# A change to a kernel

A Trainium2 kernel in raw Bass. Each change is traced through the code before it is run; then its result is given, and at the end why.

## The inputs

From the reference program:

~~~python
kernel_name = 'mk_lm_tower_d1_tok_ids256_r4_ca94a4'
~~~

The reference program's inputs, by name, type and shape:

~~~text
x: int32 [2, 1024]
L0_tok_embedding: float32 [32000, 64]
L0_tok_gates: float32 [32000]
L0_attn_ln_g: float32 [64]
L0_attn_ln_b: float32 [64]
L0_attn_w1: float32 [64, 64]
L0_attn_b1: float32 [64]
L0_attn_w2: float32 [64, 64]
L0_attn_b2: float32 [64]
L0_attn_w3: float32 [64, 64]
L0_attn_b3: float32 [64]
L0_attn_down_w: float32 [64, 128]
L0_attn_down_b: float32 [64]
L0_attn_hconv_w: float32 [64, 64, 3]
L0_attn_hconv_b: float32 [64]
L0_attn_f_inproj: float32 [2, 256, 64]
L0_attn_f_convw: float32 [2, 128, 4]
L0_attn_f_convb: float32 [2, 128]
L0_attn_f_xproj: float32 [2, 36, 128]
L0_attn_f_dtw: float32 [2, 128, 4]
L0_attn_f_dtb: float32 [2, 128]
L0_attn_f_Alog: float32 [2, 128, 16]
L0_attn_f_D: float32 [2, 128]
L0_attn_f_outw: float32 [2, 64, 128]
L0_attn_f_rms: float32 [2, 64]
L0_attn_b_inproj: float32 [2, 256, 64]
L0_attn_b_convw: float32 [2, 128, 4]
L0_attn_b_convb: float32 [2, 128]
L0_attn_b_xproj: float32 [2, 36, 128]
L0_attn_b_dtw: float32 [2, 128, 4]
L0_attn_b_dtb: float32 [2, 128]
L0_attn_b_Alog: float32 [2, 128, 16]
L0_attn_b_D: float32 [2, 128]
L0_attn_b_outw: float32 [2, 64, 128]
L0_attn_b_rms: float32 [2, 64]
L0_ffn_gate_w: float32 [64, 64]
L0_ffn_lattice_weights: float32 [64, 64, 64]
L0_ffn_out_w: float32 [64, 64]
L0_ffn_out_b: float32 [64]
L0_ffn_ln_g: float32 [64]
L0_ffn_ln_b: float32 [64]
~~~

## The kernel

This version passes the check below. Parts that the changes do not touch are left out, as marked.

~~~python
from contextlib import ExitStack
import concourse.bass as bass
from concourse import mybir
F32 = mybir.dt.float32
F32R = mybir.dt.float32r
I32 = mybir.dt.int32
U32 = mybir.dt.uint32
ALU = mybir.AluOpType
ACT = mybir.ActivationFunctionType
AX_X = mybir.AxisListType.X
P = 128
V, D = 32000, 64
NB, T = 2, 1024
J = T // P
NC = NB * J
HALF = NC // 2 * D
DI, NS, TAPS, RANK = 128, 16, 4, 4
GR = P // NS
NG = DI // GR
H = 512
BLOCKS = 4
STEPS = 2 * NG
E, TOPK = 64, 6
ES, DS = 16, 8
NE, ND = E // ES, D // DS
NZ = NB * NE * ND
EPS = 1e-5
GATE_L = 1e9
BIG = 3.0e38
LOG_MOST = 80.0
WX, WZ, CW, XB, XC, X4, DTW = 0, 128, 256, 512, 640, 768, 896
RMS, CONVB, DTB, WPACK = 1024, 1025, 1026, 1027
RES = NG + 1
IDN, SUM, ONE, IOTA, CEPS, C1, CPACK = 0, 128, 256, 384, 448, 449, 450
SEL, SELE, SPACK = 0, 1024, 1536
W1, W2, W3, DOWN, GATEW, OUTW, HCONV = 0, 64, 128, 192, 256, 320, 384
LNG, LNB, B1, HB, MPACK = 576, 577, 578, 579, 580
R_B2, R_DOWNB, R_LNG, R_LNB, R_B3, R_OUTB, R_FG, R_FB = range(8)
DA_RING, U_RING, DTA_RING, HC_RING, H_RING = 2, 3, 8, 8, 8
AHEAD = 4
LEAD = {5: 1, 6: 2, 7: 2, 8: 1, 15: 1, 16: 2, 17: 2, 18: 1}
CUT = 9
CLOSE = 7
PER_BLOCK = 25
ARENA = 34000
ZRING = 6
END = 12
OPEN, OPEN_LAG = 18, 6
OPEN_AT, OPEN_LATE = {11: 12, 15: 13, 16: 14, 18: 15}, {5: 16, 6: 17}
K_BC_SLOT = 23
K_XI, K_Z, K_DT, K_DP, K_MS, K_BC = range(6)
def group_of(k):
    return (k % 4) * 4 + k // 4
def step_no(unit, s):
    return 2 * STEPS * unit[0] + STEPS * unit[1] + s
def unit_no(unit):
    return 2 * unit[0] + unit[1]
def prep_no(unit, kind, k=0):
    i, b = unit
    if kind == K_MS:
        if isinstance(i, int) and unit == (0, 0):
            return k + 1
        i, b = (i, 0) if b else (i - 1, 1)
    first = 0 if b else 1
    at = {K_XI: 2 * k, K_Z: 2 * k + 1, K_DT: 4, K_DP: 4 + first + k, K_MS: 6 + first + k,
          K_BC: 8 + first + k}[kind]
    if isinstance(i, int) and (i, b) == (BLOCKS - 1, 1) and kind == K_BC:
        at -= 2
    return 2 + PER_BLOCK * i + 13 * b + at + 1
def x_at(i, b):
    return (NB * (i % 2) + b) * T
def x_no(slot, b, half):
    return 4 * slot + 2 * b + half + 1
def factor_steps(cur, nxt, s):
    def until(x):
        return x + AHEAD + LEAD.get(x, 0)
    first = until(s - 1) + 1 if s > -AHEAD else 0
    return [(u, t % STEPS) for t in range(first, until(s) + 1) for u in ((cur if t < STEPS else nxt),) if u is not None]
def run_slots(loop, slot, prepare, normalise, opening, close):
    for k in range(OPEN):
        opening(0, k)
        if k >= OPEN_LAG:
            opening(1, k - OPEN_LAG)
    for s in range(CUT, STEPS):
        normalise((0, 0), s)
        if s in OPEN_AT:
            opening(1, OPEN_AT[s])
    for s in range(STEPS):
        prepare((0, 0), s)
        if s in OPEN_LATE:
            opening(1, OPEN_LATE[s])
        if s == K_BC_SLOT - 1:
            for m in range(CUT, STEPS):
                normalise((0, 1), m)
    for s in range(-AHEAD, CUT):
        slot((0, 0), None, (0, 1), s)
        if s >= 0:
            prepare((0, 1), s)
    def rest_of_block(i, last):
        for s in range(CUT, STEPS):
            slot((i, 0), None, (i, 1), s)
            prepare((i, 1), s)
            if not last:
                normalise((i + 1, 0), s)
        for s in range(STEPS):
            slot((i, 1), (i, 0), None if last else (i + 1, 0), s)
            if not last:
                prepare((i + 1, 0), s)
                if s >= CUT:
                    normalise((i + 1, 1), s)
            elif s >= CLOSE:
                close(0, s - CLOSE)
        for s in range(CUT):
            slot(None if last else (i + 1, 0), (i, 1), None if last else (i + 1, 1), s)
            if not last:
                prepare((i + 1, 1), s)
            else:
                close(0, s + STEPS - CLOSE)
    with loop(0, BLOCKS - 1) as i:
        rest_of_block(i, False)
    rest_of_block(BLOCKS - 1, True)
def tower_kernel(nc, ids, table, wpack, outw, res, consts, spack, mpack, rows, lattice, out):
    with ExitStack() as ctx:
        def sb(name, shape, dt=F32):
            return ctx.enter_context(nc.sbuf_tensor(name, shape, dt))
        def sem(name):
            return ctx.enter_context(nc.semaphore(name))
# ... lines 128 to 130 left out
        bank = [ctx.enter_context(nc.psum_tensor(f"bank{i}", [P, H], F32)) for i in range(8)]
        da_bank, u_bank, y_bank, p_bank = bank[0:2], bank[2:5], bank[5:7], bank[7]
        cst = sb("cst", [P, CPACK])
        mix = sb("mix", [P, MPACK])
# ... lines 135 to 157 left out
        def cut(n):
            place[0] += n
            assert place[0] <= 45600
            return arena[:, place[0] - n:place[0]]
        xs = cut(2 * NB * T)
        after_xs = place[0]
        xn2 = cut(T + 4)
        scr_a, scr_b, scr_c, scr_r = cut(T), cut(T), cut(T), cut(T)
        dl, uu = cut(T), cut(T)
        xi, sz, brep, crep = [cut(T)], [cut(T)], [cut(T)], [cut(T)]
# ... lines 168 to 178 left out
        feat_t, x1p = cut(NB * T), cut(NB * (T + 2))
# ... lines 180 to 193 left out
        def tiles(ap, w=D):
            return ap.rearrange("p (c d) -> p c d", d=w)
        def stat(n):
            return small[:, n * NC:(n + 1) * NC]
        def tok_of(b):
            return tiles(tok, D + 1)[:, b * J:(b + 1) * J, :]
        def row_of(n, tiles_=NC):
            return row[:, n * D:(n + 1) * D].unsqueeze(1).to_broadcast([P, tiles_, D])
        def stat_of(b, n):
            return small[:, n * NC + b * J:n * NC + (b + 1) * J]
        def of_tile(ap):
            return ap.unsqueeze(2).to_broadcast([P, J, D])
        def halves(ap):
            return [ap[:, 0:HALF], ap[:, HALF:2 * HALF]]
# ... lines 208 to 212 left out
        idx_step, hard_step = sem("idx_step"), sem("hard_step")
        gathered = [sem(f"gathered{b}") for b in range(NB)]
        tanh_done, h_done = sem("tanh_done"), sem("h_done")
        ln_step, ln_square, ln_rstd, ln_log = ([sem(f"{n}{b}") for b in range(NB)]
                                               for n in ("ln_step", "ln_square", "ln_rstd", "ln_log"))
        xl_turned, xl_kept, x1_made, x1_kept = sem("xl_turned"), sem("xl_kept"), sem("x1_made"), sem("x1_kept")
        x1_zero, x2_made, x2_kept, conv_made = sem("x1_zero"), sem("x2_made"), sem("x2_kept"), sem("conv_made")
        a_capped, a_exp, a_neg, a_copied, a_fetched, xn_zero = sem("a_capped"), sem("a_exp"), sem("a_neg"), sem("a_copied"), sem("a_fetched"), sem("xn_zero")
        x_ready, x_squared, r_ready = sem("x_ready"), sem("x_squared"), sem("r_ready")
        xn_ready, w_scaled, xi_ready, z_ready = sem("xn_ready"), sem("w_scaled"), sem("xi_ready"), sem("z_ready")
        prep_mm, prep_read = sem("prep_mm"), sem("prep_read")
        dt_abs, dt_exp, dt_log, dt_made, u_made, hi_made, lo_made = (sem(n) for n in (
            "dt_abs", "dt_exp", "dt_log", "dt_made", "u_made", "hi_made", "lo_made"))
# ... lines 226 to 238 left out
        NZB = NZ // NB
        CLOSING = {0: (0, 1), 2: (2, 3), 3: (4, 5), 4: (6, 7), 8: (8, 9), 9: (10, 11), 10: (12,), 11: (13,),
                   13: (14, 15, 17), 15: (18, 19), 19: (20, 21), 20: (22,), 23: (23, 24), 25: (25,), 26: (26, 27),
                   28: (28, 29, 30), 29: (31,), 31: (32,)}
        ENDING = {1: (0, 1), 2: (3,), 4: (4, 5, 6), 6: (7, 8), 10: (9,), 11: (10, 11)}
# ... lines 244 to 263 left out
        SPREAD_AT = {0: [(0, 0), (0, NE), (0, NE + 1), (0, NE + 2)], 5: [], 6: [(0, 1)], 14: [(0, 2)], 21: [(0, 3)],
# ... lines 265 to 269 left out
        SPREADS = [part for m in sorted(SPREAD_AT) for part in SPREAD_AT[m]]
        REP_BANKS = 5
        def factors(m):
            b, n = divmod(m, NZB)
            ei, di = divmod(n, ND)
            after = max(SPREADS.index((b, NE + di)), SPREADS.index((b, ei))) + 1
            return xrep[di], srep[ei], 2 * after
        def products_until(eng, m):
            if sum(k < m for k in dve_z):
                eng.wait_ge(z_dve, sum(k < m for k in dve_z))
            if sum(k < m for k in pool_z):
                eng.wait_ge(z_pool, sum(k < m for k in pool_z))
        def second_bank(b, k):
            return bank[5] if b or k > 16 else bank[6]
        block = ctx.enter_context(nc.Block())
        @block.sync
        def _(sp):
            sp.dma_start(idx_i[:, :], ids.rearrange("b (p j) -> p b j", j=J)).then_inc(ids_in, 16)
            sp.dma_start(cst[:, :], consts).then_inc(cst_in, 16)
            sp.dma_start(mix[:, :], mpack).then_inc(mix_in, 16)
            sp.dma_start(row[:, :], rows).then_inc(row_in, 16)
            sp.dma_start(reside[:, :], res).then_inc(res_in, 16)
            sp.dma_start(sel_raw, spack).then_inc(sel_in, 16)
            sp.dma_start(wraw[:, :], wpack[0:P, :]).then_inc(w_in, 16)
            sp.dma_start(out_w[:, :], outw[0:P, :]).then_inc(outw_in, 16)
            def shift(unit):
                sp.wait_ge(xn_ready, unit_no(unit) + 1)
                sp.dma_start(xn2[D:2 * D, 2:2 + T], xn2[0:D, 3:3 + T]).then_inc(shifted, 16)
            def stack_up(unit, which):
                for k, (part, made, moved) in enumerate(((hi, hi_made, hi_moved), (lo, lo_made, lo_moved))):
                    sp.wait_ge(made, 2 * unit_no(unit) + which + 1)
                    for side in range(2):
                        cols = slice((2 * which + side) * T, (2 * which + side + 1) * T)
                        sp.dma_start(stack[unit[1]][k * D:(k + 1) * D, cols].bitcast(F32),
                                     part[side * D:(side + 1) * D, :].bitcast(F32)).then_inc(moved, 16)
            def moves(unit, after):
                stack_up(unit, 0)
                stack_up(unit, 1)
                if after is not None:
                    shift(after)
            shift((0, 0))
            moves((0, 0), (0, 1))
            with sp.Fori(0, BLOCKS - 1) as i:
                moves((i, 1), (i + 1, 0))
                sp.wait_ge(prep_read, prep_no((i, 1), K_BC, 3))
                sp.dma_start(wraw[:, :], wpack[bass.ds(i * P + P, P), :]).then_inc(w_in, 16)
                moves((i + 1, 0), (i + 1, 1))
                sp.wait_ge(out_mm, 4 * i + 4)
                sp.dma_start(out_w[:, :], outw[bass.ds(i * P + P, P), :]).then_inc(outw_in, 16)
            moves((BLOCKS - 1, 1), None)
            sp.wait_ge(lo_moved, 64 * 2 * BLOCKS)
            sp.wait_ge(hi_moved, 64 * 2 * BLOCKS)
            sp.wait_ge(prep_read, prep_no((BLOCKS - 1, 1), K_BC, 3))
            sp.wait_ge(yz_done, 4 * BLOCKS - 2)
            sp.dma_start(lat, lattice).then_inc(lat_in, 16)
            for b in range(NB):
                sp.wait_ge(out_ready, b + 1)
                sp.dma_start(out[b].rearrange("(p j) d -> p (j d)", j=J), c_mean[b]).then_inc(stored, 16)
            sp.wait_ge(stored, 32)
        @block.gpsimd
        def _(pool):
            pool.wait_ge(idx_step, 5)
            for c in range(NC):
                nc.gpsimd.indirect_dma_start(
                    tok[:, c * (D + 1):(c + 1) * (D + 1)], None, table[:, :],
                    bass.IndirectOffsetOnAxis(ap=idx_u[:, c:c + 1], axis=0)).then_inc(gathered[c // J], 16)
            def slot(cur, prev, nxt, s):
                unit, t = (cur, s - 1) if s >= 1 else (prev, STEPS - 1)
                if s < 0 or unit is None:
                    return
                b, half = unit[1], t // NG
                n = step_no(unit, t)
                pool.wait_ge(scan_done, n + 1)
                if not (isinstance(n, int) and n < HC_RING):
                    pool.wait_ge(hc_summed, n + 1 - HC_RING)
                nc.gpsimd.tensor_tensor(hcr[t % HC_RING], hst[t % H_RING], crep[b][:, half * H:(half + 1) * H],
                                        ALU.mult).then_inc(hc_done, 1)
            def normalise(unit, s):
                i, b = unit
                w = unit_no(unit)
                if s == 23:
                    pool.wait_ge(r_ready, w + 1)
                    if not isinstance(i, int) or w > 0:
                        last = (i, 0) if b else (i - 1, 1)
                        pool.wait_ge(prep_read, prep_no(last, K_Z, 1))
                    nc.gpsimd.tensor_tensor(xn2[0:D, 3:3 + T], xs[0:D, bass.ds(x_at(i, b), T)],
                                            scr_r[0:D, :], ALU.mult).then_inc(xn_ready, 1)
            def prepare(unit, s):
                b, w = unit[1], unit_no(unit)
                if s == 18:
                    pool.wait_ge(dt_log, w + 1)
                    nc.gpsimd.tensor_tensor(dl, dl, scr_c, ALU.add).then_inc(dt_made, 1)
                if s == 20:
                    pool.wait_ge(dt_made, w + 1)
                    nc.gpsimd.tensor_tensor(uu, dl, xi[b], ALU.mult).then_inc(u_made, 1)
            run_slots(pool.Fori, slot, prepare, normalise, lambda b, k: None, lambda b, k: None)
            for m in pool_z:
                x, scores, after = factors(m)
                pool.wait_ge(rep_kept, after)
                if m >= ZRING:
                    pool.wait_ge(z_used, m + 1 - ZRING)
                nc.gpsimd.tensor_tensor(zring[m % ZRING], x, scores, ALU.mult).then_inc(z_pool, 1)
        @block.scalar
        def _(act):
            eps, one = cst[:, CEPS:CEPS + 1], cst[:, C1:C1 + 1]
            def deviation(n, b):
                act.wait_ge(ln_step[b], 5 * n + 4)
                nc.scalar.activation(stat_of(b, 1), stat_of(b, 0), ACT.Ln, bias=eps, scale=1.0 / D) \
                    .then_inc(ln_log[b], 1)
                act.wait_ge(ln_log[b], n + 1)
                nc.scalar.activation(stat_of(b, 2), stat_of(b, 1), ACT.Exp, scale=-0.5).then_inc(ln_rstd[b], 1)
            def square(n, b, src, sq):
                act.wait_ge(ln_step[b], 5 * n + 3)
                nc.scalar.activation(sq, src, ACT.Square).then_inc(ln_square[b], 1)
# ... lines 384 to 390 left out
            nc.scalar.copy(a_cur[:, :], neg_a[:, 0:NG]).then_inc(a_copied, 1)
            def opening(b, k):
                if k == 0:
                    act.wait_ge(gathered[b], 16 * J)
                    nc.scalar.activation(stat_of(b, 3), tok_of(b)[:, :, D], ACT.Tanh).then_inc(tanh_done, 1)
                if k in (3, 8):
                    square((k - 3) // 5, b, o_a[b], o_b[b])
                if k in (5, 10):
                    deviation((k - 5) // 5, b)
                if k == 13:
                    for half in range(2):
                        q = 2 * b + half
                        act.wait_ge(xl_turned, q + 1)
                        nc.scalar.activation(feat_t[0:D, q * H:(q + 1) * H], bank[half][0:D, :], ACT.Identity,
                                             bias=mix[0:D, LNB:LNB + 1], scale=mix[0:D, LNG:LNG + 1]) \
                            .then_inc(xl_kept, 1)
                if k == 15:
                    x1_v = x1p[0:D, b * (T + 2) + 1:b * (T + 2) + 1 + T].rearrange("p (t j) -> p j t", j=J)
                    for half in range(2):
                        act.wait_ge(x1_made, 2 * b + half + 1)
                        nc.scalar.activation(x1_v[:, 4 * half:4 * half + 4, :],
                                             bank[2 + half][0:D, :].rearrange("p (j t) -> p j t", j=4),
                                             ACT.Identity, bias=mix[0:D, B1:B1 + 1]).then_inc(x1_kept, 1)
            def normalise(unit, s):
                i, b = unit
                w = unit_no(unit)
                if s == 10:
                    act.wait_ge(x_ready, x_no(i, b, 1))
                    if not isinstance(i, int) or w > 0:
                        act.wait_ge(xn_ready, w)
                    nc.scalar.activation(scr_r[0:D, :], xs[0:D, bass.ds(x_at(i, b), T)], ACT.Square) \
                        .then_inc(x_squared, 1)
                if s == 17:
                    for half, src in enumerate((p_bank, y_bank[1])):
                        act.wait_ge(prep_mm, prep_no(unit, K_MS, half))
                        nc.scalar.activation(scr_r[0:D, half * H:(half + 1) * H], src[0:D, :], ACT.Ln,
                                             bias=eps[0:D, :]).then_inc(prep_read, 1)
                    act.wait_ge(prep_read, prep_no(unit, K_MS, 1))
                    nc.scalar.activation(scr_r[0:D, :], scr_r[0:D, :], ACT.Exp, scale=-0.5).then_inc(r_ready, 1)
            def prepare(unit, s):
                i, b = unit
                w = unit_no(unit)
                later = not (isinstance(i, int) and w < 2)
                if s == 2:
                    act.wait_ge(prep_mm, prep_no(unit, K_XI, 0))
                    nc.scalar.activation(xi[b][:, 0:H], p_bank[:, :], ACT.Identity,
                                         bias=wraw[:, CONVB:CONVB + 1]).then_inc(prep_read, 1)
                if s == 3:
                    act.wait_ge(prep_mm, prep_no(unit, K_Z, 0))
                    nc.scalar.copy(sz[b][:, 0:H], y_bank[0][:, :]).then_inc(prep_read, 1)
                if s == 5:
                    if later:
                        act.wait_ge(yz_done, 2 * w - 2)
                    act.wait_ge(prep_mm, prep_no(unit, K_XI, 1))
                    nc.scalar.activation(xi[b][:, H:2 * H], p_bank[:, :], ACT.Identity,
                                         bias=wraw[:, CONVB:CONVB + 1]).then_inc(prep_read, 1)
                    act.wait_ge(prep_mm, prep_no(unit, K_Z, 1))
                    nc.scalar.copy(sz[b][:, H:2 * H], y_bank[0][:, :]).then_inc(prep_read, 1)
                if s == 7:
                    if b == 0:
                        act.wait_ge(prep_mm, prep_no(unit, K_DT))
                        nc.scalar.copy(w_dt[:, :], p_bank[:, 0:DI]).then_inc(prep_read, 1)
                    act.wait_ge(prep_read, prep_no(unit, K_Z, 1))
                    nc.scalar.activation(xi[b], xi[b], ACT.Silu).then_inc(xi_ready, 1)
                    nc.scalar.activation(sz[b], sz[b], ACT.Silu).then_inc(z_ready, 1)
                if s == 8 and b == 0 and not isinstance(i, int):
                    nc.scalar.copy(a_next[:, :], neg_a[:, bass.ds(i * NG, NG)]).then_inc(a_fetched, 1)
                if s in (12, 13):
                    half = s - 12
                    src = (p_bank, y_bank[1])[half]
                    act.wait_ge(prep_mm, prep_no(unit, K_DP, half))
                    nc.scalar.activation(scr_a[:, half * H:(half + 1) * H], src[:, :], ACT.Abs,
                                         bias=wraw[:, DTB:DTB + 1]).then_inc(dt_abs, 1)
                    nc.scalar.activation(dl[:, half * H:(half + 1) * H], src[:, :], ACT.Relu,
                                         bias=wraw[:, DTB:DTB + 1]).then_inc(prep_read, 1)
                if s == 14:
                    act.wait_ge(dt_abs, 2 * w + 2)
                    nc.scalar.activation(scr_b[:, :], scr_a[:, :], ACT.Exp, scale=-1.0).then_inc(dt_exp, 1)
                if s == 17:
                    act.wait_ge(dt_exp, w + 1)
                    nc.scalar.activation(scr_c[:, :], scr_b[:, :], ACT.Ln, bias=one).then_inc(dt_log, 1)
                if s in (21, 25):
                    k = (s - 21) // 4
                    act.wait_ge(u_made if k else dt_made, w + 1)
                    if k or not (isinstance(i, int) and w == 0):
                        act.wait_ge(hi_moved, 64 * w + 32 * k)
                        act.wait_ge(lo_made, 2 * w + k)
                    nc.scalar.copy(hi[:, :], uu if k else dl).then_inc(hi_made, 1)
                if s in (24, 26):
                    half = (s - 24) // 2
                    for k, (dst, src) in enumerate(((brep[b], p_bank), (crep[b], y_bank[0]))):
                        act.wait_ge(prep_mm, prep_no(unit, K_BC, 2 * half + k))
                        nc.scalar.copy(dst[:, half * H:(half + 1) * H], src[:, :]).then_inc(prep_read, 1)
# ... lines 484 to 498 left out
            def slot(cur, prev, nxt, s):
                for unit, t in factor_steps(cur, nxt, s):
                    factor(unit, t)
# ... lines 502 to 532 left out
            def end(b, k):
                if k == 1:
                    act.wait_ge(z_used, NZB * (b + 1))
                    nc.scalar.copy(c_feat[b][:, 0:H], bank[6 + b][:, :]).then_inc(lat_kept, 1)
                if k == 6:
                    square(4, b, c_a[b], c_b[b])
                if k == 8:
                    deviation(4, b)
# ... lines 541 to 559 left out
        def _(dve):
            def centre(n, b, src, cen):
                nc.vector.tensor_reduce(stat_of(b, 4), tiles(src), AX_X, ALU.add).then_inc(ln_step[b], 1)
                dve.wait_ge(ln_step[b], 5 * n + 1)
                nc.vector.tensor_scalar(stat_of(b, 5), stat_of(b, 4), -1.0 / D, None, ALU.mult).then_inc(ln_step[b], 1)
                dve.wait_ge(ln_step[b], 5 * n + 2)
                nc.vector.tensor_tensor(tiles(cen), tiles(src), of_tile(stat_of(b, 5)), ALU.add).then_inc(ln_step[b], 1)
            def sum_squares(n, b, sq):
                dve.wait_ge(ln_square[b], n + 1)
                nc.vector.tensor_reduce(stat_of(b, 0), tiles(sq), AX_X, ALU.add).then_inc(ln_step[b], 1)
            def scale(n, b, cen, dst):
                dve.wait_ge(ln_rstd[b], n + 1)
                nc.vector.tensor_tensor(tiles(dst), tiles(cen), of_tile(stat_of(b, 2)), ALU.mult).then_inc(ln_step[b], 1)
# ... lines 573 to 581 left out
            nc.vector.tensor_copy(idx_u[:, :], idx_g[:, :]).then_inc(idx_step, 1)
            nc.vector.memset(xn2[:, :], 0.0).then_inc(xn_zero, 1)
            nc.vector.memset(x1p[:, :], 0.0).then_inc(x1_zero, 1)
            dve.wait_ge(res_in, 16)
            nc.vector.tensor_scalar(alog[:, :].rearrange("p (i g) -> p i g", g=NG),
                                    reside[:, :].rearrange("p (i g) -> p i g", g=RES)[:, :, 0:NG],
                                    LOG_MOST, None, ALU.min).then_inc(a_capped, 1)
            dve.wait_ge(a_exp, 1)
            nc.vector.tensor_scalar(neg_a[:, :], alog[:, :], -1.0, None, ALU.mult).then_inc(a_neg, 1)
            def opening(b, k):
                mine = slice(b * J * D, (b + 1) * J * D)
                g, whole, k0 = tok_of(b)[:, :, D], whole_i[:, b * J:(b + 1) * J], 9 * b
                if k == 0:
# ... lines 595 to 608 left out
                    nc.vector.scalar_tensor_tensor(stat_of(b, 7), stat_of(b, 6), 0.0, stat_of(b, 6), ALU.is_lt,
                                                   ALU.add).then_inc(hard_step, 1)
                    dve.wait_ge(hard_step, k0 + 6)
                    dve.wait_ge(tanh_done, b + 1)
                    nc.vector.scalar_tensor_tensor(stat_of(b, 8), stat_of(b, 7), 1.0 / GATE_L, stat_of(b, 3),
                                                   ALU.mult, ALU.mult).then_inc(hard_step, 1)
                    dve.wait_ge(cst_in, 16)
                    nc.vector.tensor_tensor(tiles(o_a[b]), cst[:, IOTA:IOTA + D].unsqueeze(1).to_broadcast([P, J, D]),
# ... lines 617 to 631 left out
                if k == 7:
                    dve.wait_ge(ln_step[b], 5)
                    centre(1, b, hn[:, mine], o_a[b])
                if k == 11:
                    scale(1, b, o_a[b], o_b[b])
                if k == 15:
                    dve.wait_ge(row_in, 16)
                    dve.wait_ge(x2_made, b + 1)
                    nc.vector.tensor_tensor(tiles(x2[:, mine]), tiles(bank[4][:, :]), row_of(R_B2, J), ALU.add) \
                        .then_inc(x2_kept, 1)
                if k == 17:
                    for half in range(2):
                        q = 2 * b + half
                        dve.wait_ge(conv_made, q + 1)
                        nc.vector.tensor_scalar(xs[0:D, q * H:(q + 1) * H], bank[half][0:D, :],
                                                mix[0:D, HB:HB + 1], None, ALU.add).then_inc(x_ready, 1)
                    dve.wait_ge(x_ready, 2 * b + 2)
                    back = nc.vector.tensor_copy(xs[0:D, (NB + b) * T:(NB + b + 1) * T],
# ... lines 650 to 652 left out
            def prepare(unit, s):
                i, b = unit
                w = unit_no(unit)
                if s == 0 and b == 0:
                    dve.wait_ge(w_in, 16 * i + 16)
                    nc.vector.scalar_tensor_tensor(
                        w_xi[:, :].rearrange("p (a d) -> p a d", a=2),
                        wraw[:, WX:WX + DI].unsqueeze(1).to_broadcast([P, 2, DI]), wraw[:, RMS:RMS + 1],
                        wraw[:, CW:CW + 2 * DI].rearrange("p (a d) -> p a d", a=2), ALU.mult, ALU.mult)
                    nc.vector.tensor_scalar(w_z[:, :], wraw[0:D, WZ:WZ + DI], wraw[0:D, RMS:RMS + 1], None,
                                            ALU.mult).then_inc(w_scaled, 1)
                if s in (22, 26):
                    k = (s - 22) // 4
                    dve.wait_ge(hi_made, 2 * w + k + 1)
                    if k or not (isinstance(i, int) and w == 0):
                        dve.wait_ge(lo_moved, 64 * w + 32 * k)
                    nc.vector.tensor_tensor(lo[:, :], uu if k else dl, hi[:, :].bitcast(F32), ALU.subtract) \
                        .then_inc(lo_made, 1)
            def finish(unit, half):
                i, b = unit
                cols = slice(half * H, (half + 1) * H)
                n = 2 * unit_no(unit) + half
                dve.wait_ge(hc_summed, step_no(unit, NG * (half + 1)))
                if half == 0:
                    dve.wait_ge(z_ready, unit_no(unit) + 1)
                nc.vector.scalar_tensor_tensor(yz[half], xi[b][:, cols],
                                               reside[:, bass.ds(i * RES + NG, 1)], y_bank[half][:, :],
                                               ALU.mult, ALU.add).then_inc(yd_done, 1)
                dve.wait_ge(yd_done, n + 1)
                nc.vector.tensor_tensor(yz[half], yz[half], sz[b][:, cols], ALU.mult).then_inc(yz_done, 1)
            def add_out(unit, half):
                i, b = unit
                dve.wait_ge(out_mm, 2 * unit_no(unit) + half + 1)
                nc.vector.tensor_tensor(xs[0:D, bass.ds(x_at(i, b) + half * H, H)],
                                        xs[0:D, bass.ds(x_at(i, b) + half * H, H)], y_bank[half][0:D, :],
                                        ALU.add).then_inc(x_ready, 1)
            def scan(unit, t):
                half, k = divmod(t, NG)
# ... lines 691 to 693 left out
                if half == 1:
                    initial = last_h[:, k:k + 1]
                    dve.wait_ge(last_saved, 4 * unit_no(unit) + k // 4 + 1)
                else:
                    initial = 0.0
                dve.wait_ge(bx_done, n + 1)
                dve.wait_ge(dta_ready, n + 1)
                nc.vector.tensor_tensor_scan(hst[t % H_RING], dta[t % DTA_RING], u_bank[t % U_RING][:, :], initial,
                                             ALU.mult, ALU.add).then_inc(scan_done, 1)
            def slot(cur, prev, nxt, s):
                if s < 0:
                    return
                if cur is not None:
                    n = step_no(cur, s)
                    half = s // NG
                    dve.wait_ge(u_mm, n + 1)
                    nc.vector.tensor_tensor(u_bank[s % U_RING][:, :], u_bank[s % U_RING][:, :],
                                            brep[cur[1]][:, half * H:(half + 1) * H], ALU.mult).then_inc(bx_done, 1)
                if s >= 1 and cur is not None:
                    scan(cur, s - 1)
                if 5 <= s <= NG + 1 and s % 4 == 1 and cur is not None:
                    k = s - 5
                    dve.wait_ge(scan_done, step_no(cur, k + 4))
                    nc.vector.tensor_copy(
                        last_h[:, k:k + 4],
                        hst_all.rearrange("p (k t) -> p k t", t=H)[:, k % H_RING:k % H_RING + 4, H - 1]) \
                        .then_inc(last_saved, 1)
                if s == 0 and prev is not None:
                    scan(prev, STEPS - 1)
                if s == 20 and cur is not None:
                    finish(cur, 0)
                if s == 22 and cur is not None:
                    add_out(cur, 0)
                if s == 4 and prev is not None:
                    finish(prev, 1)
                if s == 6 and prev is not None:
                    add_out(prev, 1)
            def close(b, k):
# ... lines 732 to 805 left out
                if k == 28:
                    dve.wait_ge(gate_step, g0 + 5)
                    dve.wait_ge(gate_exp, b + 1)
                    nc.vector.tensor_tensor(c_weighed[b], c_b[b], c_mean[b], ALU.mult).then_inc(gate_step, 1)
                    dve.wait_ge(gate_step, g0 + 6)
                    nc.vector.tensor_reduce(stat_of(b, 9), tiles(c_weighed[b]), AX_X, ALU.add).then_inc(gate_step, 1)
                if k == 29:
                    dve.wait_ge(gate_step, g0 + 7)
                    nc.vector.reciprocal(stat_of(b, 10), stat_of(b, 9)).then_inc(gate_step, 1)
                    dve.wait_ge(gate_step, g0 + 8)
                    nc.vector.tensor_tensor(tiles(c_gate[b]), tiles(c_weighed[b]), of_tile(stat_of(b, 10)),
                                            ALU.mult).then_inc(gate_step, 1)
                if k == 32:
                    for half, src in enumerate((p_bank, second_bank(b, k))):
# ... lines 820 to 824 left out
            def end(b, k):
# ... lines 826 to 848 left out
                    dve.wait_ge(end_step, e0 + 4)
                    nc.vector.tensor_tensor(tiles(c_a[b]), tiles(c_rest[b]), row_of(R_FB, J), ALU.add) \
                        .then_inc(end_step, 1)
                if k == 11:
                    dve.wait_ge(end_step, e0 + 5)
                    nc.vector.tensor_tensor(c_mean[b], c_a[b], h[:, mine], ALU.add).then_inc(out_ready, 1)
            run_slots(dve.Fori, slot, prepare, lambda unit, s: None, opening, close)
            for products, closing, ends in FFN_STEPS:
                for m in products:
                    if m in dve_z:
                        x, scores, after = factors(m)
                        dve.wait_ge(rep_kept, after)
                        if m >= ZRING:
                            dve.wait_ge(z_used, m + 1 - ZRING)
                        nc.vector.tensor_tensor(zring[m % ZRING], x, scores, ALU.mult).then_inc(z_dve, 1)
                for k in closing:
                    close(1, k)
# ... lines 866 to 868 left out
        def _(pe):
# ... lines 870 to 873 left out
            def turn_batch(src, banks, made):
                for half, dst in enumerate(banks):
                    for m in range(4):
                        c = 4 * half + m
                        last = nc.tensor.transpose(dst[0:D, m * P:(m + 1) * P], src[:, c * D:(c + 1) * D], ident)
                    last.then_inc(made, 1)
            def opening(b, k):
                if k == 12:
                    pe.wait_ge(ln_step[b], 10)
                    if b:
                        pe.wait_ge(x_ready, 2)
                    turn_batch(o_b[b], bank[0:2], xl_turned)
                if k == 14:
                    if b:
                        pe.wait_ge(x1_kept, 2)
                    for half in range(2):
                        q = 2 * b + half
                        pe.wait_ge(xl_kept, q + 1)
                        nc.tensor.matmul(bank[2 + half][0:D, :], mix[0:D, W1:W1 + D], feat_t[0:D, q * H:(q + 1) * H],
                                         start=True, stop=True).then_inc(x1_made, 1)
                    if b:
                        pe.wait_ge(x2_kept, 1)
                    for m in range(J):
                        c = J * b + m
                        last = nc.tensor.matmul(bank[4][:, m * D:(m + 1) * D], feat_t[0:D, c * P:(c + 1) * P],
                                                mix[0:D, W2:W2 + D], start=True, stop=True)
                    last.then_inc(x2_made, 1)
                if k == 16:
                    pe.wait_ge(x1_kept, 2 * b + 2)
                    pe.wait_ge(x1_zero, 1)
                    for half in range(2):
                        for m in range(3):
                            first = b * (T + 2) + half * H + m
                            last = nc.tensor.matmul(bank[half][0:D, :], mix[0:D, HCONV + m * D:HCONV + (m + 1) * D],
                                                    x1p[0:D, first:first + H], start=(m == 0), stop=(m == 2))
                        last.then_inc(conv_made, 1)
            def product(n, dst, lhs, rhs, more=None, back=2):
                if not (isinstance(n, int) and n <= back):
                    pe.wait_ge(prep_read, n - back)
                if more is None:
                    nc.tensor.matmul(dst, lhs, rhs, start=True, stop=True).then_inc(prep_mm, 1)
                else:
                    nc.tensor.matmul(dst, lhs, rhs, start=True, stop=False)
                    nc.tensor.matmul(dst, more[0], more[1], start=False, stop=True).then_inc(prep_mm, 1)
            def normalise(unit, s):
                w = unit_no(unit)
                if s in (14, 15):
                    half = s - 14
                    pe.wait_ge(x_squared, w + 1)
                    product(prep_no(unit, K_MS, half), (p_bank, y_bank[1])[half][:, :], cst[0:D, ONE:ONE + P],
                            scr_r[0:D, half * H:(half + 1) * H])
            def prepare(unit, s):
                i, b = unit
                w = unit_no(unit)
                if s == 1:
                    if b == 0:
                        pe.wait_ge(w_scaled, i + 1)
                    pe.wait_ge(xn_ready, w + 1)
                    pe.wait_ge(shifted, 16 * w + 16)
                if s in (1, 3):
                    half = (s - 1) // 2
                    o = half * H
                    product(prep_no(unit, K_XI, half), p_bank[:, :], w_xi[:, 0:DI], xn2[:, o:o + H],
                            (w_xi[:, DI:2 * DI], xn2[:, o + 2:o + 2 + H]))
                if s in (2, 4):
                    half = (s - 2) // 2
                    o = half * H + 3
                    product(prep_no(unit, K_Z, half), y_bank[0][:, :], w_z[:, :], xn2[0:D, o:o + H])
                if s == 6 and b == 0:
                    product(prep_no(unit, K_DT), p_bank[:, 0:DI], wraw[0:RANK, X4:X4 + DI],
                            wraw[0:RANK, DTW:DTW + DI])
                if s in (10, 11):
                    half = s - 10
                    o = half * H
                    if half == 0:
                        pe.wait_ge(xi_ready, w + 1)
                    elif not (isinstance(i, int) and w == 0):
                        pe.wait_ge(x_ready, x_no(i + 1, b, 1))
                    product(prep_no(unit, K_DP, half), (p_bank, y_bank[1])[half][:, :], w_dt[:, :],
                            xi[b][:, o:o + H], back=1 if b == 0 and half == 0 else 2)
                if s in (23, 25):
                    half = (s - 23) // 2
                    o = half * H
                    product(prep_no(unit, K_BC, 2 * half), p_bank[:, :], wraw[:, XB:XB + P], xi[b][:, o:o + H])
                    if half == 0 and not (isinstance(i, int) and w == 0):
                        last = (i, 0) if b else (i - 1, 1)
                        pe.wait_ge(x_ready, x_no(last[0] + 2, last[1], 0))
                    product(prep_no(unit, K_BC, 2 * half + 1), y_bank[0][:, :], wraw[:, XC:XC + P],
                            xi[b][:, o:o + H])
            def spread_step(unit, which, t, dst):
                half, k = divmod(t, NG)
                side, g = divmod(group_of(k), NG // 2)
                first = (2 * which + side) * T + half * H
                return nc.tensor.matmul(dst[:, :], sel[:, SEL + g * P:SEL + (g + 1) * P],
                                        stack[unit[1]][:, first:first + H], start=True, stop=True)
            def sum_states(unit, t0):
# ... lines 970 to 972 left out
                if k0 == 0:
# ... lines 974 to 976 left out
                    if isinstance(unit[0], int) and unit == (BLOCKS - 1, 1):
                        pe.wait_ge(prep_read, prep_no(unit, K_BC, 3))
                        if half == 1:
                            pe.wait_ge(q_kept, 2)
                    else:
                        nxt = (unit[0] + 1, 0) if unit[1] else (unit[0], 1)
                        kind = K_Z if half == 0 else K_DP if isinstance(nxt[0], int) and nxt == (BLOCKS - 1, 1) else K_MS
                        after = nxt if kind != K_MS else (nxt[0] + 1, 0) if nxt[1] else (nxt[0], 1)
                        pe.wait_ge(prep_read, prep_no(after, kind, 1))
                for k in range(k0, k0 + 4):
                    q, m = divmod(group_of(k), 4)
# ... lines 988 to 991 left out
            def out_product(unit, half):
                pe.wait_ge(yz_done, 2 * unit_no(unit) + half + 1)
                if unit[1] == 0 and half == 0:
                    pe.wait_ge(outw_in, 16 * unit[0] + 16)
                nc.tensor.matmul(y_bank[half][0:D, :], out_w[:, :], yz[half], start=True, stop=True) \
                    .then_inc(out_mm, 1)
            def slot(cur, prev, nxt, s):
                if s == -AHEAD:
                    pe.wait_ge(x_ready, 8)
                    pe.wait_ge(x1_kept, 4)
                    pe.wait_ge(x2_kept, 2)
                unit, t = (cur, s + 1) if s + 1 < STEPS else (nxt, 0)
                if unit is not None and s + 1 >= 0:
                    n = step_no(unit, t)
                    if t == 0:
                        pe.wait_ge(hi_moved, 64 * unit_no(unit) + 64)
                        pe.wait_ge(lo_moved, 64 * unit_no(unit) + 64)
                    back = U_RING if t >= U_RING else t + STEPS - (STEPS - 1 - (STEPS - 1 - t) % U_RING)
                    if not (isinstance(n, int) and n < U_RING):
                        pe.wait_ge(scan_done, n + 1 - back)
                    spread_step(unit, 1, t, u_bank[t % U_RING]).then_inc(u_mm, 1)
                for unit, t in factor_steps(cur, nxt, s):
                    n = step_no(unit, t)
                    if t == 0:
                        pe.wait_ge(hi_moved, 64 * unit_no(unit) + 32)
                        pe.wait_ge(lo_moved, 64 * unit_no(unit) + 32)
                    if not (isinstance(n, int) and n < DA_RING):
                        pe.wait_ge(dta_ready, n + 1 - DA_RING)
                    spread_step(unit, 0, t, da_bank[t % DA_RING]).then_inc(da_mm, 1)
                if s >= 6 and s % 4 == 2 and cur is not None:
                    sum_states(cur, s - 6)
                if s == 2 and prev is not None:
                    sum_states(prev, STEPS - 4)
                if s == 21 and cur is not None:
                    out_product(cur, 0)
                if s == 5 and prev is not None:
                    out_product(prev, 1)
            def close(b, k):
                if k == 1:
                    pe.wait_ge(cat_act, b + 1)
                    pe.wait_ge(cat_dve, b + 1)
                    if b == 0:
                        pe.wait_ge(prep_read, prep_no((BLOCKS - 1, 1), K_BC, 3))
                    else:
                        pe.wait_ge(gate_low, 2)
# ... lines 1037 to 1066 left out
            def end(b, k):
                if k == 3:
                    pe.wait_ge(lat_kept, b + 1)
                    if b:
                        pe.wait_ge(end_step, 3)
                    for half, dst in enumerate((bank[6 + b], bank[5])):
                        r_ = slice(half * D, (half + 1) * D)
                        for m in range(4):
                            last = nc.tensor.matmul(dst[:, m * D:(m + 1) * D], c_feat[b][r_, m * P:(m + 1) * P],
                                                    mix[r_, OUTW:OUTW + D], start=True, stop=True)
                        last.then_inc(proj_made, 1)
            run_slots(pe.Fori, slot, prepare, normalise, opening, close)
            def use_product(m):
                b, n = divmod(m, NZB)
                if m in pool_z:
                    pe.wait_ge(z_pool, pool_z.index(m) + 1)
                else:
                    pe.wait_ge(z_dve, dve_z.index(m) + 1)
                for half in range(2):
                    last = nc.tensor.matmul(bank[6 + b][half * D:(half + 1) * D, :], lat[:, n * D:(n + 1) * D],
                                            zring[m % ZRING][:, half * H:(half + 1) * H],
                                            start=(n == 0), stop=(n == NZB - 1), tile_position=(0, half * D))
                last.then_inc(z_used, 1)
# ... lines 1090 to 1135 left out
def kernel(**inputs):
# ... lines 1137 to 1158 left out
    mp = np.zeros((P, MPACK), np.float32)
    t = "L0_attn_"
    mp[:D, W1:W1 + D], mp[:D, W2:W2 + D], mp[:D, W3:W3 + D] = a[t + "w1"].T, a[t + "w2"].T, a[t + "w3"].T
    mp[:, DOWN:DOWN + D] = a[t + "down_w"].T
    mp[:D, GATEW:GATEW + E] = a["L0_ffn_gate_w"].T
    mp[:D, OUTW:OUTW + D] = mp[D:, OUTW:OUTW + D] = a["L0_ffn_out_w"].T
    for k in range(3):
        mp[:D, HCONV + k * D:HCONV + (k + 1) * D] = a[t + "hconv_w"][:, :, k].T
    mp[:D, LNG], mp[:D, LNB], mp[:D, B1], mp[:D, HB] = a[t + "ln_g"], a[t + "ln_b"], a[t + "b1"], a[t + "hconv_b"]
    rows = np.concatenate([a[t + "b2"], a[t + "down_b"], a[t + "ln_g"], a[t + "ln_b"], a[t + "b3"],
                           a["L0_ffn_out_b"], a["L0_ffn_ln_g"], a["L0_ffn_ln_b"]])
    arrays = {
        "ids": np.ascontiguousarray(a["x"]),
        "table": np.concatenate([a["L0_tok_embedding"], a["L0_tok_gates"][:, None]], axis=1),
# ... lines 1173 to 1183 left out
    aps = [nc.dram_tensor("in_" + k, v.shape, mybir.dt.from_np(v.dtype), kind="ExternalInput").ap()
           for k, v in arrays.items()]
    out = nc.dram_tensor("out_0", (NB, T, D), F32, kind="ExternalOutput").ap()
# ... lines 1187 to 1190 left out
~~~

## The check

Each version is built for the chip and then run in the instruction-level simulator with its race detector on. The run must end, and the outputs must be finite and agree with the reference within bounds. A version can fail by a data race, a semaphore race, a deadlock, NaN or inf, wrong values, a read of memory that it has not written, or a refusal by the build. The simulator fills memory that was never written with NaN and refuses most reads of bytes that still belong to an earlier tile.

## Change 1, to the kernel above

~~~diff
--- before.py
+++ after.py
@@ -34,7 +34,7 @@
 IDN, SUM, ONE, IOTA, CEPS, C1, CPACK = 0, 128, 256, 384, 448, 449, 450
 SEL, SELE, SPACK = 0, 1024, 1536
 W1, W2, W3, DOWN, GATEW, OUTW, HCONV = 0, 64, 128, 192, 256, 320, 384
-LNG, LNB, B1, HB, MPACK = 576, 577, 578, 579, 580
+LNG, LNB, B1, HB, MPACK = 512, 513, 514, 515, 516
 R_B2, R_DOWNB, R_LNG, R_LNB, R_B3, R_OUTB, R_FG, R_FB = range(8)
 DA_RING, U_RING, DTA_RING, HC_RING, H_RING = 2, 3, 8, 8, 8
 AHEAD = 4
@@ -46,8 +46,7 @@
 ZRING = 6
 END = 12
 OPEN, OPEN_LAG = 18, 6
-OPEN_AT, OPEN_LATE = {11: 12, 15: 13, 16: 14, 18: 15}, {5: 16, 6: 17}
-K_BC_SLOT = 23
+OPEN_AT, OPEN_LATE = {11: 12, 15: 13, 16: 14, 18: 15}, {7: 16, 8: 17}
 K_XI, K_Z, K_DT, K_DP, K_MS, K_BC = range(6)
 def group_of(k):
     return (k % 4) * 4 + k // 4
@@ -89,9 +88,8 @@
         prepare((0, 0), s)
         if s in OPEN_LATE:
             opening(1, OPEN_LATE[s])
-        if s == K_BC_SLOT - 1:
-            for m in range(CUT, STEPS):
-                normalise((0, 1), m)
+        if s >= CUT:
+            normalise((0, 1), s)
     for s in range(-AHEAD, CUT):
         slot((0, 0), None, (0, 1), s)
         if s >= 0:
@@ -216,7 +214,7 @@
         ln_step, ln_square, ln_rstd, ln_log = ([sem(f"{n}{b}") for b in range(NB)]
                                                for n in ("ln_step", "ln_square", "ln_rstd", "ln_log"))
         xl_turned, xl_kept, x1_made, x1_kept = sem("xl_turned"), sem("xl_kept"), sem("x1_made"), sem("x1_kept")
-        x1_zero, x2_made, x2_kept, conv_made = sem("x1_zero"), sem("x2_made"), sem("x2_kept"), sem("conv_made")
+        x1_again, x1_zero, x2_made, x2_kept, conv_made = sem("x1_again"), sem("x1_zero"), sem("x2_made"), sem("x2_kept"), sem("conv_made")
         a_capped, a_exp, a_neg, a_copied, a_fetched, xn_zero = sem("a_capped"), sem("a_exp"), sem("a_neg"), sem("a_copied"), sem("a_fetched"), sem("xn_zero")
         x_ready, x_squared, r_ready = sem("x_ready"), sem("x_squared"), sem("r_ready")
         xn_ready, w_scaled, xi_ready, z_ready = sem("xn_ready"), sem("w_scaled"), sem("xi_ready"), sem("z_ready")
@@ -281,6 +279,24 @@
                 eng.wait_ge(z_pool, sum(k < m for k in pool_z))
         def second_bank(b, k):
             return bank[5] if b or k > 16 else bank[6]
+        def pool_share_of_norm(eng, ops, unit, s):
+            i, b = unit
+            w = unit_no(unit)
+            if s == 23:
+                eng.wait_ge(r_ready, w + 1)
+                if not isinstance(i, int) or w > 0:
+                    last = (i, 0) if b else (i - 1, 1)
+                    eng.wait_ge(prep_read, prep_no(last, K_Z, 1))
+                ops.tensor_tensor(xn2[0:D, 3:3 + T], xs[0:D, bass.ds(x_at(i, b), T)],
+                                  scr_r[0:D, :], ALU.mult).then_inc(xn_ready, 1)
+        def pool_share(eng, ops, unit, s):
+            b, w = unit[1], unit_no(unit)
+            if s == 18:
+                eng.wait_ge(dt_log, w + 1)
+                ops.tensor_tensor(dl, dl, scr_c, ALU.add).then_inc(dt_made, 1)
+            if s == 20:
+                eng.wait_ge(dt_made, w + 1)
+                ops.tensor_tensor(uu, dl, xi[b], ALU.mult).then_inc(u_made, 1)
         block = ctx.enter_context(nc.Block())
         @block.sync
         def _(sp):
@@ -345,23 +361,11 @@
                 nc.gpsimd.tensor_tensor(hcr[t % HC_RING], hst[t % H_RING], crep[b][:, half * H:(half + 1) * H],
                                         ALU.mult).then_inc(hc_done, 1)
             def normalise(unit, s):
-                i, b = unit
-                w = unit_no(unit)
-                if s == 23:
-                    pool.wait_ge(r_ready, w + 1)
-                    if not isinstance(i, int) or w > 0:
-                        last = (i, 0) if b else (i - 1, 1)
-                        pool.wait_ge(prep_read, prep_no(last, K_Z, 1))
-                    nc.gpsimd.tensor_tensor(xn2[0:D, 3:3 + T], xs[0:D, bass.ds(x_at(i, b), T)],
-                                            scr_r[0:D, :], ALU.mult).then_inc(xn_ready, 1)
+                if not (isinstance(unit[0], int) and unit == (0, 0)):
+                    pool_share_of_norm(pool, nc.gpsimd, unit, s)
             def prepare(unit, s):
-                b, w = unit[1], unit_no(unit)
-                if s == 18:
-                    pool.wait_ge(dt_log, w + 1)
-                    nc.gpsimd.tensor_tensor(dl, dl, scr_c, ALU.add).then_inc(dt_made, 1)
-                if s == 20:
-                    pool.wait_ge(dt_made, w + 1)
-                    nc.gpsimd.tensor_tensor(uu, dl, xi[b], ALU.mult).then_inc(u_made, 1)
+                if not (isinstance(unit[0], int) and unit == (0, 0)):
+                    pool_share(pool, nc.gpsimd, unit, s)
             run_slots(pool.Fori, slot, prepare, normalise, lambda b, k: None, lambda b, k: None)
             for m in pool_z:
                 x, scores, after = factors(m)
@@ -635,6 +639,12 @@
                 if k == 11:
                     scale(1, b, o_a[b], o_b[b])
                 if k == 15:
+                    x1_v = x1p[D:2 * D, b * (T + 2):b * (T + 2) + T].rearrange("p (t j) -> p j t", j=J)
+                    for half in range(2):
+                        dve.wait_ge(x1_kept, 2 * b + half + 1)
+                        nc.vector.tensor_scalar(x1_v[:, 4 * half:4 * half + 4, :],
+                                                bank[2 + half][0:D, :].rearrange("p (j t) -> p j t", j=4),
+                                                mix[0:D, B1:B1 + 1], None, ALU.add).then_inc(x1_again, 1)
                     dve.wait_ge(row_in, 16)
                     dve.wait_ge(x2_made, b + 1)
                     nc.vector.tensor_tensor(tiles(x2[:, mine]), tiles(bank[4][:, :]), row_of(R_B2, J), ALU.add) \
@@ -661,6 +671,8 @@
                         wraw[:, CW:CW + 2 * DI].rearrange("p (a d) -> p a d", a=2), ALU.mult, ALU.mult)
                     nc.vector.tensor_scalar(w_z[:, :], wraw[0:D, WZ:WZ + DI], wraw[0:D, RMS:RMS + 1], None,
                                             ALU.mult).then_inc(w_scaled, 1)
+                if isinstance(i, int) and w == 0:
+                    pool_share(dve, nc.vector, unit, s)
                 if s in (22, 26):
                     k = (s - 22) // 4
                     dve.wait_ge(hi_made, 2 * w + k + 1)
@@ -668,6 +680,9 @@
                         dve.wait_ge(lo_moved, 64 * w + 32 * k)
                     nc.vector.tensor_tensor(lo[:, :], uu if k else dl, hi[:, :].bitcast(F32), ALU.subtract) \
                         .then_inc(lo_made, 1)
+            def normalise(unit, s):
+                if isinstance(unit[0], int) and unit == (0, 0):
+                    pool_share_of_norm(dve, nc.vector, unit, s)
             def finish(unit, half):
                 i, b = unit
                 cols = slice(half * H, (half + 1) * H)
@@ -852,7 +867,7 @@
                 if k == 11:
                     dve.wait_ge(end_step, e0 + 5)
                     nc.vector.tensor_tensor(c_mean[b], c_a[b], h[:, mine], ALU.add).then_inc(out_ready, 1)
-            run_slots(dve.Fori, slot, prepare, lambda unit, s: None, opening, close)
+            run_slots(dve.Fori, slot, prepare, normalise, opening, close)
             for products, closing, ends in FFN_STEPS:
                 for m in products:
                     if m in dve_z:
@@ -886,6 +901,7 @@
                 if k == 14:
                     if b:
                         pe.wait_ge(x1_kept, 2)
+                        pe.wait_ge(x1_again, 2)
                     for half in range(2):
                         q = 2 * b + half
                         pe.wait_ge(xl_kept, q + 1)
@@ -900,13 +916,15 @@
                     last.then_inc(x2_made, 1)
                 if k == 16:
                     pe.wait_ge(x1_kept, 2 * b + 2)
+                    pe.wait_ge(x1_again, 2 * b + 2)
                     pe.wait_ge(x1_zero, 1)
                     for half in range(2):
-                        for m in range(3):
-                            first = b * (T + 2) + half * H + m
-                            last = nc.tensor.matmul(bank[half][0:D, :], mix[0:D, HCONV + m * D:HCONV + (m + 1) * D],
-                                                    x1p[0:D, first:first + H], start=(m == 0), stop=(m == 2))
-                        last.then_inc(conv_made, 1)
+                        first = b * (T + 2) + half * H
+                        nc.tensor.matmul(bank[half][0:D, :], mix[:, HCONV:HCONV + D], x1p[:, first:first + H],
+                                         start=True, stop=False)
+                        nc.tensor.matmul(bank[half][0:D, :], mix[0:D, HCONV + D:HCONV + 2 * D],
+                                         x1p[0:D, first + 2:first + 2 + H], start=False, stop=True) \
+                            .then_inc(conv_made, 1)
             def product(n, dst, lhs, rhs, more=None, back=2):
                 if not (isinstance(n, int) and n <= back):
                     pe.wait_ge(prep_read, n - back)
@@ -999,6 +1017,7 @@
                 if s == -AHEAD:
                     pe.wait_ge(x_ready, 8)
                     pe.wait_ge(x1_kept, 4)
+                    pe.wait_ge(x1_again, 4)
                     pe.wait_ge(x2_kept, 2)
                 unit, t = (cur, s + 1) if s + 1 < STEPS else (nxt, 0)
                 if unit is not None and s + 1 >= 0:
@@ -1162,8 +1181,8 @@
     mp[:, DOWN:DOWN + D] = a[t + "down_w"].T
     mp[:D, GATEW:GATEW + E] = a["L0_ffn_gate_w"].T
     mp[:D, OUTW:OUTW + D] = mp[D:, OUTW:OUTW + D] = a["L0_ffn_out_w"].T
-    for k in range(3):
-        mp[:D, HCONV + k * D:HCONV + (k + 1) * D] = a[t + "hconv_w"][:, :, k].T
+    for k, (rows_, at) in enumerate(((slice(0, D), HCONV), (slice(D, 2 * D), HCONV), (slice(0, D), HCONV + D))):
+        mp[rows_, at:at + D] = a[t + "hconv_w"][:, :, k].T
     mp[:D, LNG], mp[:D, LNB], mp[:D, B1], mp[:D, HB] = a[t + "ln_g"], a[t + "ln_b"], a[t + "b1"], a[t + "hconv_b"]
     rows = np.concatenate([a[t + "b2"], a[t + "down_b"], a[t + "ln_g"], a[t + "ln_b"], a[t + "b3"],
                            a["L0_ffn_out_b"], a["L0_ffn_ln_g"], a["L0_ffn_ln_b"]])
~~~

### Trace

1. The diff, in order.
 - `LNG..MPACK` become 512..516; the `mix` tile and `mpack` shrink.
 - `OPEN_LATE` becomes {7: 16, 8: 17}; `K_BC_SLOT` goes; `normalise((0, 1), s)` is interleaved from `CUT` (scr_r, p_bank, y_bank[1], prep_mm, prep_read).
 - New semaphore `x1_again`.
 - `pool_share_of_norm` and `pool_share` are factored out; for unit (0, 0) VectorE runs them, otherwise GpSimd (xn2, dl, uu; xn_ready, dt_made, u_made).
 - VectorE `opening` k == 15 writes x1p[64:128] from bank[2], bank[3].
 - TensorE k == 14, k == 16 and slot -4 gain `x1_again` waits; the convolution becomes two matmuls, the first with K = 128.
 - The host packs tap 1 into rows 64..127.

2. Layout of `mix`. HCONV = 384 now takes two blocks of 64, 384..511, so LNG = 512 meets its end and the last column, HB, is 515. The host writes tap 0 to rows 0..63 of 384..447, tap 1 to rows 64..127 of the same columns, tap 2 to rows 0..63 of 448..511. Other groups keep their columns. `rows_` does not shadow `rows`. Widths agree.

3. Does the stacked convolution give the old sum? Lower column base+1+t holds x1[t]; tap m read column first+m. The upper write starts at base, so upper column base+t holds x1[t], which is lower column base+t+1. One K = 128 matmul at `first` gives taps 0 and 1; the second at `first + 2` gives tap 2. For half 1, the upper read covers base+512..base+1023, inside the T = 1024 written columns. The lower edges still come from the memset. Flags are start on the first, stop on the last, one group per bank. Values agree.

4. Is the new VectorE write legal and ordered? It reads PSUM partitions 0..63 with one tensor input, an SBUF [64, 1] scalar, and writes SBUF partitions 64..127. The Trainium skill allows one PSUM tensor input, and its held model describes input and output quadrants separately, as a start delay. The write is fp32 to SBUF. `mix` is ready transitively: TensorE and ScalarE read it before `x1_kept`. The memset of x1p precedes on the same engine, and `x1_kept` descends from ln_step values issued by VectorE after that memset.

5. Bank conflict on bank[2], bank[3]? VectorE waits `x1_kept` 2b+half+1, so ScalarE has left bank[2] before VectorE reads it; meanwhile ScalarE may read bank[3], another bank. For b = 1 TensorE waits `x1_again` 2 before overwriting at k == 14. The tower's U matmuls wait `x1_again` 4 at s == -AHEAD. k == 16 waits 2b+2, so both halves are written before the convolution reads them. Closed.

6. Does the extra wait close a cycle in the opening? At k = 15 VectorE issues `opening(0, 15)` and waits on ScalarE's `opening(0, 15)`. Before it ScalarE has `opening(1, 8)` (k = 14), waiting ln_step[1] >= 8. VectorE's `opening(1, 7)` was issued at k = 13, so that is supplied. For b = 0 TensorE's k == 14 waits only `xl_kept`. For b = 1, at s = 18, ScalarE first passes normalise s = 17, fed by TensorE's 14 and 15, neither needing VectorE's later work. VectorE's norm at 23 follows. No cycle.

7. Product numbering with the moved norm. For (0, 0): XI 3, 5; Z 4, 6; DT 7; DP 8, 9; BC 12..15. MS of (0, 1) is 10, 11. TensorE now issues DP at s = 10, 11, MS at 14, 15, BC at 23, 25: still 8..15 in order. ScalarE's reads: DP at 12, 13, MS at 17, BC at 24, 26: same order. MS 10 into p_bank waits prep_read 8, the DP half 0 read of p_bank. MS 11 into y_bank[1] waits 9, that bank's read. BC 12 waits 10 and 13 waits 11. Banks are free each time.

8. Can ScalarE stall at normalise (0, 1), s = 10? It waits x_ready 4 and xn_ready 1. x_ready 4 comes from VectorE's `opening(1, 17)` at s = 8, after TensorE's `opening(1, 16)` at s = 7, which waits x1_kept 4 and x1_again 4, both issued in the previous loop. xn_ready 1 is VectorE's norm at s = 23 of that loop. With 5 and 6 changed to 7 and 8, both still precede s = 10. scr_r is overwritten only after xn_ready 1, so the (0, 0) product has read it. Part of `opening` 17 is left out (the x_ready increments of the copy back); its position on VectorE relative to other x_ready increments is unchanged.

9. xn2 overwritten early? GpSimd's norm for (0, 1) waits r_ready 2 and prep_read 6, Z half 1 of (0, 0), after XI 5. So TensorE has finished with xn2. The (0, 0) shift was complete before TensorE passed `shifted` 16. The next shift waits xn_ready 2, after both stack_up calls, so its DMA cannot run early.

10. Two engines now increment xn_ready, dt_made and u_made. Can a wait be met by the wrong one? xn_ready: GpSimd's increment follows r_ready 2, behind ScalarE's wait for xn_ready 1, VectorE's increment. dt_made: GpSimd needs dt_log 2, issued after ScalarE's s = 21 wait for dt_made 1. u_made: GpSimd needs dt_made 2, which follows ScalarE's s = 25 wait for u_made 1. Every pair is ordered.

11. dl and uu on VectorE for (0, 0). At s = 18 it waits dt_log 1, after ScalarE's Relu into dl and Ln into scr_c. At s = 20 it waits dt_made 1, a semaphore between dependent VectorE instructions, as the Trainium skill demands for a same-engine read after write. The lo subtraction waits hi_made, behind dt_made or u_made. Then dl is rewritten for (0, 1) after ScalarE waited u_made 1 and lo_made 1. uu of (0, 1) is behind TensorE's lo_moved 64, hence lo_made 2. No race.

12. Guards. Inside the loops unit[0] is symbolic, so `isinstance` keeps VectorE out and GpSimd in; for the last integer block w is 6 or 7, so again GpSimd. Each share runs once per unit. VectorE's xn2 norm has both SBUF inputs at partition 0; dl, scr_c and xi start alike. `K_BC_SLOT` has no remaining printed use. Arena aliases and the semaphore total are partly left out; growth is one semaphore.

13. Weighing. No failure follows from the printed lines. The riskiest access is the new VectorE read of bank[2] and bank[3] against TensorE's next write, closed by `pe.wait_ge(x1_again, 2)` and `pe.wait_ge(x1_again, 4)`. The shared semaphores are closed by the r_ready and dt_log chains. The forecast is a pass, with residual risk in the unprinted arena aliases.

Verdict before the run: it passes the check (chance of passing: 86 in 100).

### Result

The version passed the check.

## Why change 1 passed

A near version failed with a data race:

~~~text
PsumBankConflict: PSUM bank conflict (core 0): Activation READ(bank2) and the earlier DVE READ(bank2) both use PSUM bank 2, partitions 0-31, and nothing orders them: the earlier instruction is DVE instruction #48 and engine Activation is only synchronized with DVE instructions through #47.
[cut]
~~~

From that version to this one:

~~~diff
--- before.py
+++ after.py
@@ -642,5 +642,5 @@
                     x1_v = x1p[D:2 * D, b * (T + 2):b * (T + 2) + T].rearrange("p (t j) -> p j t", j=J)
                     for half in range(2):
-                        dve.wait_ge(x1_made, 2 * b + half + 1)
+                        dve.wait_ge(x1_kept, 2 * b + half + 1)
                         nc.vector.tensor_scalar(x1_v[:, 4 * half:4 * half + 4, :],
                                                 bank[2 + half][0:D, :].rearrange("p (j t) -> p j t", j=4),
~~~

The easiest place to break is the added second reader of `bank[2]` and `bank[3]`. ScalarE's `opening` k == 15 reads each half after `act.wait_ge(x1_made, 2 * b + half + 1)`. VectorE now reads the same 64 partitions of the same bank in its own k == 15.

The rule is on the PSUM skill page: two different engines may not access one bank and 32-partition quadrant at once, and reads against reads count.

In the near version VectorE also waited on `x1_made`. TensorE's one increment then released both readers, with nothing between them. The message says so: "Activation READ(bank2) and the earlier DVE READ(bank2)", partitions 0-31, DVE #48, with Activation synchronized only through #47. The bank means half 0; the batch is not named, likely b = 0.

In the passing version `dve.wait_ge(x1_kept, 2 * b + half + 1)` waits for the increment on ScalarE's read of that half, so the reads are ordered. While VectorE reads `bank[2]`, ScalarE may be in `bank[3]`, another bank. For b = 1, `pe.wait_ge(x1_again, 2)` holds TensorE until both VectorE reads are done, so `x1_made` 3, and ScalarE's next read, come later.

On a chip (not run) overlapping reads would raise `PSUM_COLLISION` and could return wrong data, by that page.

The trace in hindsight. The forecast was right. Step 5 decided it: the `x1_kept` count 2b+half+1 puts VectorE's read of a bank after ScalarE's, and the near version's message shows that this wait is what orders them. Step 13 instead names TensorE's next write as the riskiest partner; the partner in the near version's failure was ScalarE's read.

Recounted: products 3 to 15 for unit (0, 0) with the MS of (0, 1) at 10 and 11, `ln_step[1]` 8, `x_ready` 4, the `mix` columns 384 to 515, and the `x1_again` waits 2, 2b+2 and 4.

Step 4's readiness of `mix` rests on an unprinted wait for `mix_in`; step 8 rests partly on the left-out copy in `opening`, and step 12 leaves arena aliases open. The simulator pass settles these doubts for the check only.

To carry over. When a change gives a second engine a read of a PSUM bank, check that one reader waits for the other's completion and not only for the producer, since two reads of one bank and quadrant by different engines collide if nothing orders them. Check also that the producer's next write waits for both readers.
